# A change to a kernel

A Trainium2 kernel in raw Bass. Each change is traced through the code before it is run; then its result is given, and at the end why.

## The inputs

From the reference program:

~~~python
kernel_name = 'mk_cond_resid_d4_seqx_r2_3b558b'
~~~

The reference program's inputs, by name, type and shape:

~~~text
x: float32 [32, 128, 512]
itok_B_0_2: int32 [32]
itok_B_0_6: int32 [32]
condB_zX: float32 [32]
condB_zY: float32 [32]
condB_zR: float32 [32]
itok_B_0_7: int32 [32]
L0_cond_W1: float32 [512, 128]
L0_cond_b1: float32 [128]
L0_cond_v: float32 [128]
L1_cond_down_w: float32 [8, 512, 128]
L1_cond_down_b: float32 [8, 128]
L1_cond_up_w: float32 [8, 128, 512]
L1_cond_up_b: float32 [8, 512]
L1_cond_ln_g: float32 [8, 512]
L1_cond_ln_b: float32 [8, 512]
L3_cond_W1: float32 [512, 2048]
L3_cond_b1: float32 [2048]
L3_cond_W2: float32 [2048, 384]
L3_cond_b2: float32 [384]
L3_cond_We: float32 [8, 2048, 128]
L3_cond_be: float32 [8, 128]
~~~

## The kernel

This version passes the check below. Parts that the changes do not touch are left out, as marked.

~~~python
from contextlib import ExitStack
import concourse.bass as bass
from concourse import mybir
F32 = mybir.dt.float32
F32R = mybir.dt.float32r
I32 = mybir.dt.int32
BF16 = mybir.dt.bfloat16
ALU = mybir.AluOpType
ACT = mybir.ActivationFunctionType
AX = mybir.AxisListType
P = 128
NSEQ = 32
D = 512
DC = D // P
NPAIR = NSEQ // 2
TOK = 2 * P
HID = 2048
HC = HID // P
SH = 384
EX = 128
NPROF = 8
NEXP = 8
NEG = -1e30
# ... lines 24 to 38 stand in the diff
        def psum(name, shape):
            return ctx.enter_context(nc.psum_tensor(name, shape, F32))
        def sem(name):
            return ctx.enter_context(nc.semaphore(name))
        w1_hi = sb("w1_hi", [P, HC, DC, P], F32R)
# ... lines 44 to 65 stand in the diff
        ub_sb = sb("ub_sb", [P, D])
        lng_sb = sb("lng_sb", [P, D])
        lnb_sb = sb("lnb_sb", [P, D])
# ... lines 69 to 91 stand in the diff
        cnt = sb("cnt", [P, NSEQ])
        rows = sb("rows", [P, 2])
        half = sb("half", [P, 1])
# ... lines 95 to 97 left out
        rden = sb("rden", [P, 2])
# ... lines 99 to 104 stand in the diff
        sc = psum("sc", [P, 2, TOK])
        small = psum("small", [P, 4, P])
        turn = psum("turn", [P, DC, P])
        wide = psum("wide", [P, D])
# ... lines 109 to 115 stand in the diff
        w_in = [sem("w_in0"), sem("w_in1")]
        e_in = [sem(f"e_in{i}") for i in range(ESLOTS)]
        w1_hi_made, w1_lo_made = sem("w1_hi_made"), sem("w1_lo_made")
        w2_hi_made, w2_lo_made = sem("w2_hi_made"), sem("w2_lo_made")
        e_hi_made, e_lo_made = sem("e_hi_made"), sem("e_lo_made")
        xT_in, x_in = sem("xT_in"), sem("x_in")
        dw_in, uw_in = sem("dw_in"), sem("uw_in")
        ub_in, lnb_in, lng_in = sem("ub_in"), sem("lnb_in"), sem("lng_in")
        be_in = sem("be_in")
# ... lines 125 to 138 stand in the diff
        h_done, gelu_made = sem("h_done"), sem("gelu_made")
# ... lines 140 to 146 stand in the diff
            def index(row, k):
                return nc.sync.value_load(idx[0:1, row, bass.ds(k, 1)], min_val=0, max_val=7)
            def load_xT(s):
# ... lines 150 to 164 stand in the diff
            def load_biases(e, k):
                need(sp, xb_made, 2 * k)
                sp.dma_start(ub_sb[:, :], every(ub, e)).then_inc(ub_in, 16)
                sp.dma_start(lnb_sb[:, :], every(lnb, e)).then_inc(lnb_in, 16)
            def load_gain(e, k):
                need(sp, scaled_made, k)
                sp.dma_start(lng_sb[:, :], every(lng, e)).then_inc(lng_in, 16)
            def load_expert_bias(es, p):
                need(sp, res_made, 4 * p)
                for j in range(2):
                    sp.dma_start(be_sb[:, j, :], every(be, es[j])).then_inc(be_in, 16)
            def load_weights(w, es):
# ... lines 177 to 183 stand in the diff
                sp.dma_start(st[:, W1C + EX:W1C + EX + SH], w2[rows_, :]).then_inc(w_in[w % 2], 16)
                for j in range(2):
                    at = W1C + j * (EX + SH)
                    sp.dma_start(st[:, at:at + EX],
                                 we[bass.ds(es[j], 1), rows_, :].rearrange("a p n -> p (a n)")).then_inc(w_in[w % 2], 16)
            def load_experts(p, c, es):
                slot = c % ESLOTS
                if isinstance(p, int) and p == 1 and c < ESLOTS:
                    sp.wait_ge(w1_lo_made, HC)
                    sp.wait_ge(w2_lo_made, HC)
# ... lines 194 to 199 left out
            def store(p):
                for j in range(2):
                    sp.wait_ge(sum_made, 4 * p + 2 * j + 2)
                    sp.dma_start(out[bass.ds(2 * p + j, 1)].rearrange("a p n -> p (a n)"), res[:, j, :]).then_inc(stored, 16)
            def step(p, front, mlp):
                s = p + 1
                more = front and not (isinstance(s, int) and s == NPAIR - 1)
                if mlp:
                    es = [index(1, 2 * p + j) for j in range(2)]
                if mlp and front:
                    es_next = [index(1, 2 * s + j) for j in range(2)]
                if front:
# ... lines 212 to 275 stand in the diff
            with nc.sync.Fori(1, NPAIR - 2) as p:
# ... lines 277 to 280 left out
            sp.wait_ge(stored, 16 * NSEQ)
        @block.gpsimd
        def _(pool):
            def fill(tile, value):
                pool.memset(tile, value).then_inc(masks_made, 1)
# ... lines 286 to 292 stand in the diff
                pool.affine_select(out=tile, in_=tile, compare_op=op, fill=value, base=base,
                                   pattern=[[step_f, n]], channel_multiplier=step_p).then_inc(masks_made, 1)
# ... lines 295 to 341 stand in the diff
                step(p, True, True)
            step(NPAIR - 1, False, True)
        @block.scalar
# ... lines 345 to 351 stand in the diff
                act.wait_ge(e_in[c % ESLOTS], 64 * (p - 1) + 32 * (c // ESLOTS) + 32)
                act.wait_ge(out_done, HC * (p - 1) + 2 * c + 2)
                act.copy(experts_of(w2e_hi, c), estage[:, c % ESLOTS, :, :, :]).then_inc(e_hi_made, 1)
            def step(p, front, mlp):
                s = p + 1
                first = isinstance(p, int) and p == 0
                for t in range(HC):
                    if mlp:
                        n = HC * p + t
                        act.wait_ge(h_done, n + 1)
                        act.activation(h_slot(t), h_slot(t), ACT.Gelu, bias=b1_sb[:, t:t + 1]).then_inc(gelu_made, 1)
# ... lines 363 to 369 stand in the diff
                        for j in range(2):
                            act.activation(prob[:, j, :], prob[:, j, :], ACT.Exp, bias=nmax[:, j:j + 1],
# ... lines 372 to 395 stand in the diff
                        c = t // 2 + 1
                        if c < EPER and not first:
                            split_experts_hi(p, c)
                        if c == EPER and front:
                            split_experts_hi(p + 1, 0)
# ... lines 401 to 408 stand in the diff
                step(p, True, True)
            step(NPAIR - 1, False, True)
        @block.vector
        def _(dve):
            made = [0]
            def table(ins):
                made[0] += 1
# ... lines 416 to 430 stand in the diff
                table(dve.tensor_scalar(nzr[:, :], cnt[:, :], 0.0, None, ALU.is_equal))
                table(dve.tensor_scalar(qb[:, :], cnt[:, :], 1.0, None, ALU.is_equal))
                table(dve.tensor_tensor(cnt[:, :], nzr[:, :], qb[:, :], ALU.add))
# ... lines 434 to 450 stand in the diff
                                  experts_of(w2e_hi, c).bitcast(F32), ALU.subtract).then_inc(e_lo_made, 1)
            def add_residual(p):
                dve.wait_ge(out_done, HC * (p + 1))
                need(dve, res_made, 4 * (p + 1))
                for j, cols, at in ((0, slice(0, SH), EX), (0, slice(SH, D), 0), (1, slice(0, SH), 0), (1, slice(SH, D), SH)):
                    dve.tensor_tensor(res[:, j, cols], acc[j][:, at:at + cols.stop - cols.start], res[:, j, cols],
                                      ALU.add).then_inc(sum_made, 1)
            def step(p, front, mlp):
                s = p + 1
                first = isinstance(p, int) and p == 0
                for t in range(HC):
# ... lines 462 to 475 left out
                    if mlp:
# ... lines 477 to 482 left out
                        dve.tensor_tensor(h_lo[:, t % 2, :], h_slot(t), h_hi[:, t % 2, :].bitcast(F32),
                                          ALU.subtract).then_inc(h_lo_made, 1)
                    if front and t == 1:
                        need(dve, sc_done, s + 1)
                        need(dve, pen_made, 6 * (s + 1))
                        dve.tensor_tensor(prob[:, :, :], sc[:, 1, :].rearrange("p (j n) -> p j n", j=2), prob[:, :, :],
                                          ALU.add).then_inc(ms_made, 1)
                        need(dve, ms_made, s + 1)
# ... lines 491 to 496 stand in the diff
                        need(dve, den_made, s + 1)
# ... lines 498 to 545 stand in the diff
                        c = t // 2 + 1
                        if c < EPER and not first:
# ... lines 548 to 550 left out
                for j in range(2 if front else 0):
                    need(dve, x3T_hi_made, 2 * s + j + 1)
                    dve.tensor_tensor(x3T_lo[:, :, j * P:(j + 1) * P], turned[j],
                                      x3T_hi[:, :, j * P:(j + 1) * P].bitcast(F32), ALU.subtract).then_inc(x3T_lo_made, 1)
            setup()
            step(-1, True, False)
            step(0, True, True)
            with nc.vector.Fori(1, NPAIR - 1) as p:
                step(p, True, True)
# ... lines 560 to 562 left out
        def _(pe):
            def mlp_in(p, t):
                n = HC * p + t
                if isinstance(p, int) and p == 0:
                    pe.wait_ge(w1_lo_made, t + 1)
# ... lines 568 to 575 left out
            def mlp_out(p, t):
# ... lines 577 to 584 left out
                for j in range(2):
                    cols = slice(j * P, j * P + D)
                    for i, (v, w) in enumerate(((h_hi, w2e_hi), (h_hi, w2e_lo), (h_lo, w2e_hi))):
                        last = pe.matmul(acc[j][:, :], v[:, t % 2, j * P:(j + 1) * P], w[:, t, cols],
                                         start=(t == 0 and i == 0), stop=(t == HC - 1 and i == 2))
                last.then_inc(out_done, 1)
            def transposes(dst, src, done):
# ... lines 592 to 597 stand in the diff
                    need(pe, th_made, s)
                    for c in range(DC):
                        last = pe.matmul(sc[:, 0, :], l0_w1_sb[:, c, :], xT_v[:, c, :], start=(c == 0), stop=(c == DC - 1))
                    last.then_inc(hid_done, 1)
# ... lines 602 to 653 stand in the diff
                    if mlp and t == 0 and not (isinstance(p, int) and p == 0):
                        mlp_out(p - 1, HC - 1)
# ... lines 656 to 659 left out
                    if front and t == HC - 1:
                        for j in range(2):
# ... lines 662 to 664 left out
# ... lines 665 to 673 stand in the diff
                step(p, True, True)
# ... lines 675 to 680 stand in the diff
    import numpy as np
    import concourse.bacc as bacc
    from concourse.bass_utils import run_bass_kernel_spmd as run
    def row(name):
        return np.ascontiguousarray(inputs[name]).reshape(1, -1)
    def same(name):
        return np.ascontiguousarray(inputs[name])
    x = same("x")
    arrays = {
# ... lines 690 to 702 stand in the diff
# ... lines 703 to 709 left out
~~~

## The check

Each version is built for the chip and then run in the instruction-level simulator with its race detector on. The run must end, and the outputs must be finite and agree with the reference within bounds. A version can fail by a data race, a semaphore race, a deadlock, NaN or inf, wrong values, a read of memory that it has not written, or a refusal by the build. The simulator fills memory that was never written with NaN and refuses most reads of bytes that still belong to an earlier tile. The race detector takes semaphore waits and drains, with what follows from them, as order. Queue order serves between TensorE's matmuls and transposes, except in the row-tile case below; on another engine it does not order a compute instruction's write after an earlier compute instruction's read, whatever the distance. It also counts as data races, when nothing orders them, two engines on one PSUM bank and 32-partition quadrant, reads included; two matmuls from different row tiles of one tiling mode into one bank and quadrant; and two Pool instructions in which different Q7 cores both read or both write the same 16 partitions, the cores being counted from each operand's start partition. A wait on an engine's compute instruction covers its earlier compute instructions. Most reads of SBUF or PSUM bytes last written under another tensor's name are refused, padding included.

## Change 1, to the kernel above

~~~diff
--- before.py
+++ after.py
@@ -24,15 +24,18 @@
 EPS = 1e-5
 W1C = DC * P
 W2C = EX + SH + EX
-ESLOTS = 4
+ESLOTS = 2
 EPER = HC // 2
-WEIGHTS_EARLY = 8
+WEIGHTS_EARLY = 13
+T_PT, T_POOL, T_TURN, T_DOWN, T_UP, T_LAP = (3, 5), (4, 6), (5, 7), (6, 8), (7, 9), (10, 12)
+T_NORM, T_X2 = (8, 10), (9, 11)
+T_RES = 3
 def need(eng, sem, n):
     if isinstance(n, int) and n <= 0:
         return
     eng.wait_ge(sem, n)
-def build(nc, x, xT, pt, prof, zX, zY, zR, expert, l0_w1, l0_b1, l0_v, dw, db, uw, ub, lng, lnb,
-          w1, b1T, w2, b2, we, be, out):
+def build(nc, x, xT, pt, prof, zXYR, expert, l0_w1, cols_in, dw, db, uw, ub, lng, lnb,
+          w1, w2, b2, we, be, out):
     with ExitStack() as ctx:
         def sb(name, shape, dt=F32):
             return ctx.enter_context(nc.sbuf_tensor(name, shape, dt))
@@ -44,22 +47,25 @@
         w1_lo = sb("w1_lo", [P, HC, DC, P], F32R)
         w2e_hi = sb("w2e_hi", [P, HC, W2C], F32R)
         w2e_lo = sb("w2e_lo", [P, HC, W2C], F32R)
-        stage = sb("stage", [P, 2, W1C + W2C])
-        estage = stage[:, :, :].rearrange("p a n -> p (a n)")[:, 0:ESLOTS * 2 * 2 * EX].rearrange(
-            "p (s h j n) -> p s h j n", s=ESLOTS, h=2, j=2)
+        stage = sb("stage", [P, W1C + W2C])
+        res_stage = sb("res_stage", [P, W1C + W2C])
+        wstage = [stage[:, :], res_stage[:, :]]
+        estage = stage[:, 0:ESLOTS * 2 * 2 * EX].rearrange("p (s h j n) -> p s h j n", s=ESLOTS, h=2, j=2)
+        res = res_stage[:, 0:2 * D].rearrange("p (j n) -> p j n", j=2)
         x3T_hi = sb("x3T_hi", [P, DC, TOK], F32R)
         x3T_lo = sb("x3T_lo", [P, DC, TOK], F32R)
         h_hi = sb("h_hi", [P, 2, TOK], F32R)
         h_lo = sb("h_lo", [P, 2, TOK], F32R)
         x3 = sb("x3", [P, 2, D])
-        res = sb("res", [P, 2, D])
         fm = sb("fm", [P, DC * TOK])
         xT_v = fm[:, :].rearrange("p (c n) -> p c n", c=DC)
         x1T_v = fm[:, :].rearrange("p (j c n) -> p j c n", j=2, c=DC)
         xt = sb("xt", [P, 2, D])
-        ya = sb("ya", [P, D])
-        xb = sb("xb", [P, D])
-        x2 = sb("x2", [P, D + 2])
+        ya = sb("ya", [P, 2, D])
+        wide_hi = sb("wide_hi", [P, D], F32R)
+        wide_lo = sb("wide_lo", [P, D], F32R)
+        side_hi = sb("side_hi", [P, P], F32R)
+        side_lo = sb("side_lo", [P, P], F32R)
         dw_sb = sb("dw_sb", [P, DC, P])
         uw_sb = sb("uw_sb", [P, D])
         db_sb = sb("db_sb", [P, 1])
@@ -69,23 +75,19 @@
         be_sb = sb("be_sb", [P, 2, EX])
         b2_sb = sb("b2_sb", [P, SH])
         th = sb("th", [P, TOK])
-        z = th[:, 0:P]
-        probT = th[:, P:2 * P]
         prob = sb("prob", [P, 2, P])
         l0_w1_sb = sb("l0_w1_sb", [P, DC, P])
         vrep = sb("vrep", [P, P])
         ident = sb("ident", [P, P])
         after = sb("after", [P, P], BF16)
         before = sb("before", [P, P], BF16)
-        lap = sb("lap", [P, P])
-        l0_b1_sb = sb("l0_b1_sb", [P, 1])
-        l0_v_sb = sb("l0_v_sb", [P, 1])
-        b1_sb = sb("b1_sb", [P, HC])
+        lap = sb("lap", [P, P], F32R)
+        cols = sb("cols", [P, HC + 2])
+        b1_sb, l0_b1_sb, l0_v_sb = cols[:, 0:HC], cols[:, HC:HC + 1], cols[:, HC + 1:HC + 2]
         idx = sb("idx", [1, 2, NSEQ], I32)
         pt_i = sb("pt_i", [P, NSEQ], I32)
-        zx = sb("zx", [P, NSEQ])
-        zy = sb("zy", [P, NSEQ])
-        zr = sb("zr", [P, NSEQ])
+        zxyr = sb("zxyr", [P, 3, NSEQ])
+        zx, zy, zr = (zxyr[:, i, :] for i in range(3))
         nzr = sb("nzr", [P, NSEQ])
         qb = sb("qb", [P, NSEQ])
         cp = sb("cp", [P, 3, NSEQ])
@@ -99,6 +101,7 @@
         stats = sb("stats", [P, 6])
         mv = sb("mv", [P, 2])
         vpe = sb("vpe", [P, 1])
+        warm = sb("warm", [P, 1])
         rstd = sb("rstd", [P, 1])
         acc = [psum("acc0", [P, D]), psum("acc1", [P, D])]
         h_ps = [psum("h_ps0", [P, D]), psum("h_ps1", [P, D])]
@@ -109,7 +112,7 @@
         turned = [turn[:, :, :], wide[:, :].rearrange("p (c n) -> p c n", c=DC)]
         def h_slot(t):
             return h_ps[t % 2][:, 0:TOK]
-        consts_in = sem("consts_in")
+        l0_in, par_in, b2_in = sem("l0_in"), sem("par_in"), sem("b2_in")
         idx_in = sem("idx_in")
         masks_made = sem("masks_made")
         tab = sem("tab")
@@ -125,14 +128,16 @@
         hid_done, th_made, sc_done = sem("hid_done"), sem("th_made"), sem("sc_done")
         pen_made, ms_made, nmax_made = sem("pen_made"), sem("ms_made"), sem("nmax_made")
         exp_made, den_made, rden_made = sem("exp_made"), sem("den_made"), sem("rden_made")
-        pT_done, pT_made, pool_done, x1_made = sem("pT_done"), sem("pT_made"), sem("pool_done"), sem("x1_made")
+        pT_done, pool_done, x1_made = sem("pT_done"), sem("pool_done"), sem("x1_made")
+        wide_hi_made, wide_lo_made = sem("wide_hi_made"), sem("wide_lo_made")
+        side_hi_made, side_lo_made = sem("side_hi_made"), sem("side_lo_made")
         xb_made = sem("xb_made")
         x1T_done, x1T_made = sem("x1T_done"), sem("x1T_made")
         down_done, z_made, up_done = sem("down_done"), sem("z_made"), sem("up_done")
         y_made, stats_made, mv_made = sem("y_made"), sem("stats_made"), sem("mv_made")
         eps_set, vpe_made, rstd_made = sem("eps_set"), sem("vpe_made"), sem("rstd_made")
         norm_made, scaled_made = sem("norm_made"), sem("scaled_made")
-        x2_made, pad_made = sem("x2_made"), sem("pad_made")
+        x2_made, edge_made = sem("x2_made"), sem("edge_made")
         nb_made, q_made, u_made = sem("nb_made"), sem("q_made"), sem("u_made")
         v_made, lap_done, x3_made = sem("v_made"), sem("lap_done"), sem("x3_made")
         x3T_done, x3T_hi_made, x3T_lo_made = sem("x3T_done"), sem("x3T_hi_made"), sem("x3T_lo_made")
@@ -140,7 +145,6 @@
         h_hi_made, h_lo_made = sem("h_hi_made"), sem("h_lo_made")
         out_done = sem("out_done")
         res_made, sum_made, stored = sem("res_made"), sem("sum_made"), sem("stored")
-        NCONST = 10
         block = ctx.enter_context(nc.Block())
         @block.sync
         def _(sp):
@@ -150,15 +154,16 @@
                 need(sp, down_done, 2 * s)
                 sp.dma_start(xT_v, xT[:, bass.ds(s * TOK, TOK)].rearrange("(c p) n -> p c n", p=P)).then_inc(xT_in, 16)
             def load_x(s):
-                need(sp, xb_made, 4 * s)
-                need(sp, x1T_done, 2 * s)
+                need(sp, wide_lo_made, 6 * s)
+                need(sp, u_made, 2 * s)
+                need(sp, nb_made, 2 * s)
                 sp.dma_start(xt[:, :, :], x[bass.ds(2 * s, 2)].rearrange("j p n -> p j n")).then_inc(x_in, 16)
             def load_down(e, k):
                 need(sp, z_made, k)
                 sp.dma_start(dw_sb[:, :, :], dw[bass.ds(e, 1)].rearrange("a (c p) n -> p (a c) n", p=P)).then_inc(dw_in, 16)
                 sp.dma_start(db_sb[:, :], db[bass.ds(e, 1)].rearrange("a (p o) -> p (a o)", o=1)).then_inc(dw_in, 16)
-            def load_up(e, k):
-                need(sp, up_done, k)
+            def load_up(e, split_before):
+                need(sp, wide_lo_made, split_before)
                 sp.dma_start(uw_sb[:, :], uw[bass.ds(e, 1)].rearrange("a p n -> p (a n)")).then_inc(uw_in, 16)
             def every(src, e):
                 return src[bass.ds(e, 1)].rearrange("a n -> (a n)").partition_broadcast(P)
@@ -177,7 +182,7 @@
                 if w >= 2:
                     sp.wait_ge(w1_lo_made, w - 1)
                     sp.wait_ge(w2_lo_made, w - 1)
-                st = stage[:, w % 2, :]
+                st = wstage[w % 2]
                 rows_ = slice(w * P, (w + 1) * P)
                 sp.dma_start(st[:, 0:W1C].rearrange("p (c n) -> p c n", c=DC),
                              w1[:, rows_].rearrange("(c p) n -> p c n", p=P)).then_inc(w_in[w % 2], 16)
@@ -212,64 +217,58 @@
                     e1 = index(0, 2 * s + 1)
                 if more:
                     e2 = index(0, 2 * s + 2)
+                first = isinstance(p, int) and p == 0
                 for t in range(HC):
-                    if mlp and t == 1 and not (isinstance(p, int) and p == 0):
+                    if mlp and t == 1 and not first:
                         store(p - 1)
                     if mlp and t % 2 == 0:
-                        c = t // 2 + 5
-                        first = isinstance(p, int) and p == 0
-                        if first and t == 8:
+                        c = t // 2 + 1 + ESLOTS
+                        if first and t == 6:
                             for cc in range(ESLOTS):
                                 load_experts(1, cc, es_next)
-                        if (not first and (c < EPER or front)) or (first and t == 14):
+                        if (not first and (c < EPER or front)) or (first and t == HC - 2):
                             load_experts(p + c // EPER, c % EPER, es if c < EPER else es_next)
+                    if mlp and front and t == 4:
+                        load_expert_bias(es_next, s)
                     if front and t == 5:
                         load_biases(e1, 2 * s + 1)
-                    if mlp and front and t == 6:
-                        load_expert_bias(es_next, s)
-                    if front and t == 7:
+                    if front and t == 6:
                         load_down(e1, 2 * s + 1)
+                        load_up(e1, 6 * s + 3)
                     if front and t == 8:
-                        load_up(e1, 2 * s + 1)
-                    if front and t == 9:
                         load_gain(e1, 2 * s + 1)
-                    if more and t == 11:
+                    if more and t == 9:
                         load_xT(s + 1)
                         load_down(e2, 2 * s + 2)
-                    if more and t == 12:
+                        load_up(e2, 6 * s + 4)
+                        load_biases(e2, 2 * s + 2)
+                    if more and t == 11:
+                        load_gain(e2, 2 * s + 2)
+                    if more and t == 13:
                         load_x(s + 1)
-                        load_up(e2, 2 * s + 2)
-                        load_biases(e2, 2 * s + 2)
-                    if more and t == 13:
-                        load_gain(e2, 2 * s + 2)
-                    if front and not mlp and t % 2 == 1 and t // 2 + 2 < WEIGHTS_EARLY:
-                        load_weights(t // 2 + 2, es_first)
-                    if front and not mlp and t == HC - 1:
-                        for w in range(WEIGHTS_EARLY, WEIGHTS_EARLY + 2):
-                            load_weights(w, es_first)
-                    if mlp and isinstance(p, int) and p == 0 and t + WEIGHTS_EARLY + 2 < HC:
-                        load_weights(t + WEIGHTS_EARLY + 2, es)
+                    if front and not mlp and 2 <= t < WEIGHTS_EARLY + 2:
+                        load_weights(t, es_first)
+                    if first and t == 0:
+                        load_weights(HC - 1, es)
+            load_xT(0)
+            sp.dma_start(l0_w1_sb[:, :, :], l0_w1.rearrange("(c p) n -> p c n", p=P)).then_inc(l0_in, 16)
+            sp.dma_start(cols[:, :], cols_in).then_inc(l0_in, 16)
+            sp.dma_start(pt_i[:, :], pt.rearrange("a n -> (a n)").partition_broadcast(P)).then_inc(par_in, 16)
             sp.dma_start(idx[:, 0, :], prof).then_inc(idx_in, 16)
             sp.dma_start(idx[:, 1, :], expert).then_inc(idx_in, 16)
-            load_xT(0)
-            sp.dma_start(l0_w1_sb[:, :, :], l0_w1.rearrange("(c p) n -> p c n", p=P)).then_inc(consts_in, 16)
-            sp.dma_start(l0_b1_sb[:, :], l0_b1).then_inc(consts_in, 16)
-            sp.dma_start(l0_v_sb[:, :], l0_v).then_inc(consts_in, 16)
-            sp.dma_start(pt_i[:, :], pt.rearrange("a n -> (a n)").partition_broadcast(P)).then_inc(consts_in, 16)
-            for dst, src in ((zx, zX), (zy, zY), (zr, zR)):
-                sp.dma_start(dst[:, :], src.rearrange("a n -> (a n)").partition_broadcast(P)).then_inc(consts_in, 16)
             load_x(0)
-            sp.dma_start(b1_sb[:, :], b1T).then_inc(consts_in, 16)
-            sp.dma_start(b2_sb[:, :], b2.rearrange("a n -> (a n)").partition_broadcast(P)).then_inc(consts_in, 16)
+            sp.dma_start(zxyr[:, :, :].rearrange("p a n -> p (a n)"),
+                         zXYR.rearrange("a n -> (a n)").partition_broadcast(P)).then_inc(par_in, 16)
             sp.wait_ge(idx_in, 32)
             e_first = index(0, 0)
             es_first = [index(1, j) for j in range(2)]
+            load_biases(e_first, 0)
             load_down(e_first, 0)
             load_up(e_first, 0)
-            load_biases(e_first, 0)
+            load_weights(0, es_first)
             load_gain(e_first, 0)
-            for w in range(2):
-                load_weights(w, es_first)
+            load_weights(1, es_first)
+            sp.dma_start(b2_sb[:, :], b2.rearrange("a n -> (a n)").partition_broadcast(P)).then_inc(b2_in, 16)
             load_expert_bias(es_first, 0)
             step(-1, True, False)
             step(0, True, True)
@@ -286,7 +285,8 @@
             fill(ident[:, :], 0.0)
             fill(after[:, :], 0.0)
             fill(before[:, :], 0.0)
-            fill(lap[:, :], 0.0)
+            lap_raw = ya[:, 0, 0:P]
+            fill(lap_raw, 0.0)
             fill(half[:, :], -0.5)
             pool.wait_ge(masks_made, 5)
             def mark(tile, value, base, step_p, step_f, op, n=P):
@@ -295,47 +295,48 @@
             mark(ident[:, :], 1.0, 0, 1, -1, ALU.not_equal)
             mark(after[:, :], 1.0, 0, 1, -1, ALU.is_ge)
             mark(before[:, :], 1.0, 0, -1, 1, ALU.is_ge)
-            mark(lap[:, :], -2.0, 0, 1, -1, ALU.not_equal)
+            mark(lap_raw, -2.0, 0, 1, -1, ALU.not_equal)
             pool.wait_ge(masks_made, 9)
-            mark(lap[:, :], 1.0, -1, 1, -1, ALU.not_equal)
+            mark(lap_raw, 1.0, -1, 1, -1, ALU.not_equal)
             pool.wait_ge(masks_made, 10)
-            mark(lap[:, :], 1.0, 1, 1, -1, ALU.not_equal)
+            mark(lap_raw, 1.0, 1, 1, -1, ALU.not_equal)
             pool.wait_ge(masks_made, 11)
-            mark(lap[:, 0:1], 2.0, -1, 1, 0, ALU.not_equal, 1)
-            mark(lap[:, P - 1:P], 2.0, -(P - 2), 1, 0, ALU.not_equal, 1)
+            pool.wait_ge(masks_made, 12)
+            mark(lap_raw[:, 0:1], 2.0, -1, 1, 0, ALU.not_equal, 1)
+            mark(lap_raw[:, P - 1:P], 2.0, -(P - 2), 1, 0, ALU.not_equal, 1)
+            pool.wait_ge(masks_made, 14)
+            pool.tensor_copy(lap[:, :], lap_raw).then_inc(masks_made, 1)
             def step(p, front, mlp):
                 s = p + 1
                 for t in range(HC):
-                    for j in range(2 if front else 0):
-                        k = 2 * s + j
-                        if t == (4, 10)[j]:
-                            need(pool, x1_made, k + 1)
-                            need(pool, v_made, k)
-                            need(pool, ub_in, 16 * (k + 1))
-                            pool.tensor_tensor(ya[:, :], xt[:, j, :], ub_sb[:, :], ALU.add).then_inc(xb_made, 1)
-                            need(pool, lnb_in, 16 * (k + 1))
-                            pool.tensor_tensor(xb[:, :], xt[:, j, :], lnb_sb[:, :], ALU.add).then_inc(xb_made, 1)
-                        if t == (7, 11)[j]:
-                            need(pool, vpe_made, k + 1)
-                            pool.tensor_tensor(rstd[:, :], vpe[:, :], half[:, :], ALU.pow).then_inc(rstd_made, 1)
-                        if t == (8, 12)[j]:
-                            need(pool, norm_made, k + 1)
-                            need(pool, lng_in, 16 * (k + 1))
-                            pool.tensor_tensor(ya[:, :], ya[:, :], lng_sb[:, :], ALU.mult).then_inc(scaled_made, 1)
-                        if t == (9, 13)[j]:
-                            need(pool, pad_made, k + 1)
-                            pool.tensor_tensor(ya[:, :], x2[:, 0:D], x2[:, 2:D + 2], ALU.add).then_inc(nb_made, 1)
-                            need(pool, q_made, k + 1)
-                            pool.tensor_tensor(xb[:, :], xb[:, :], x2[:, 1:D + 1], ALU.mult).then_inc(u_made, 1)
-                    if mlp and t == 5:
+                    if mlp and t == T_RES:
                         need(pool, stored, 32 * p)
                         need(pool, x3_made, 2 * (p + 1))
                         need(pool, be_in, 32 * (p + 1))
                         if isinstance(p, int) and p == 0:
-                            pool.wait_ge(consts_in, 16 * NCONST - 16)
+                            pool.wait_ge(b2_in, 16)
+                            pool.wait_ge(w1_lo_made, HC)
+                            pool.wait_ge(w2_lo_made, HC)
                         for j in range(2):
                             pool.tensor_tensor(res[:, j, 0:SH], x3[:, j, 0:SH], b2_sb[:, :], ALU.add).then_inc(res_made, 1)
                             pool.tensor_tensor(res[:, j, SH:D], x3[:, j, SH:D], be_sb[:, j, :], ALU.add).then_inc(res_made, 1)
+                    for j in range(2 if front else 0):
+                        k = 2 * s + j
+                        if t == T_POOL[j]:
+                            need(pool, x1_made, k + 1)
+                            need(pool, v_made, k - 1)
+                            need(pool, ub_in, 16 * (k + 1))
+                            pool.tensor_tensor(ya[:, j, :], xt[:, j, :], ub_sb[:, :], ALU.add).then_inc(xb_made, 1)
+                            need(pool, lnb_in, 16 * (k + 1))
+                            need(pool, x3T_done, 2 * s)
+                            need(pool, res_made, 4 * s)
+                            pool.tensor_tensor(x3[:, j, :], xt[:, j, :], lnb_sb[:, :], ALU.add).then_inc(xb_made, 1)
+                        if t == T_UP[j]:
+                            need(pool, vpe_made, k + 1)
+                            pool.tensor_tensor(rstd[:, :], vpe[:, :], half[:, :], ALU.pow).then_inc(rstd_made, 1)
+                        if t == T_X2[j]:
+                            need(pool, x2_made, k + 1)
+                            pool.tensor_tensor(ya[:, j, 1:D - 1], xt[:, j, 0:D - 2], xt[:, j, 2:D], ALU.add).then_inc(nb_made, 1)
             step(-1, True, False)
             step(0, True, True)
             with nc.gpsimd.Fori(1, NPAIR - 1) as p:
@@ -345,7 +346,7 @@
         def _(act):
             def split_weights_hi(w):
                 act.wait_ge(w_in[w % 2], 64 * (w // 2 + 1))
-                st = stage[:, w % 2, :]
+                st = wstage[w % 2]
                 act.copy(w1_hi[:, w, :, :], st[:, 0:W1C].rearrange("p (c n) -> p c n", c=DC)).then_inc(w1_hi_made, 1)
                 act.copy(w2e_hi[:, w, :], st[:, W1C:W1C + W2C]).then_inc(w2_hi_made, 1)
             def split_experts_hi(p, c):
@@ -363,7 +364,6 @@
                     if front and t == 0:
                         need(act, hid_done, s + 1)
                         need(act, sc_done, s)
-                        need(act, up_done, 2 * s)
                         act.activation(th[:, :], sc[:, 0, :], ACT.Tanh, bias=l0_b1_sb[:, 0:1]).then_inc(th_made, 1)
                     if front and t == 1:
                         need(act, nmax_made, s + 1)
@@ -372,24 +372,45 @@
                                            accum_out=esum[:, j:j + 1]).then_inc(exp_made, 1)
                     for j in range(2 if front else 0):
                         k = 2 * s + j
-                        if t == (3, 7)[j]:
+                        if t == T_PT[j]:
+                            need(act, x_in, 16 * (s + 1))
+                            if j == 0:
+                                need(act, lap_done, k)
+                            else:
+                                need(act, pool_done, k)
+                            act.copy(wide_hi[:, :], xt[:, j, :]).then_inc(wide_hi_made, 1)
+                            if j == 0:
+                                need(act, up_done, k)
                             need(act, pT_done, k + 1)
-                            need(act, pool_done, k)
-                            act.copy(probT, small[:, 0, :]).then_inc(pT_made, 1)
-                        if t == (5, 9)[j]:
+                            act.copy(side_hi[:, :], small[:, 0, :]).then_inc(side_hi_made, 1)
+                        if t == T_TURN[j]:
                             need(act, x1T_done, k + 1)
                             act.copy(x1T_v[:, j, :, :], turn[:, :, :]).then_inc(x1T_made, 1)
-                        if t == (6, 10)[j]:
+                        if t == T_DOWN[j]:
+                            need(act, uw_in, 16 * (k + 1))
+                            if j == 0:
+                                need(act, pool_done, k + 2)
+                            else:
+                                need(act, up_done, k)
+                            act.copy(wide_hi[:, :], uw_sb[:, :]).then_inc(wide_hi_made, 1)
                             need(act, down_done, k + 1)
                             need(act, dw_in, 32 * (k + 1))
-                            need(act, up_done, k)
-                            act.activation(z, small[:, 1, :], ACT.Relu, bias=db_sb[:, 0:1]).then_inc(z_made, 1)
-                        if t == (9, 13)[j]:
+                            act.activation(small[:, 1, :], small[:, 1, :], ACT.Relu, bias=db_sb[:, 0:1]).then_inc(z_made, 1)
+                            need(act, z_made, k + 1)
+                            act.copy(side_hi[:, :], small[:, 1, :]).then_inc(side_hi_made, 1)
+                        if t == T_X2[j]:
                             need(act, x2_made, k + 1)
-                            act.activation(xb[:, :], x2[:, 1:D + 1], ACT.Identity, bias=qb[:, bass.ds(k, 1)],
+                            if j == 0:
+                                need(act, up_done, k + 2)
+                            else:
+                                need(act, lap_done, k)
+                            act.copy(wide_hi[:, :], xt[:, j, :]).then_inc(wide_hi_made, 1)
+                            if isinstance(k, int) and k == 0:
+                                act.wait_ge(tab, TAB_OPS)
+                            act.activation(x3[:, j, :], xt[:, j, :], ACT.Identity, bias=qb[:, bass.ds(k, 1)],
                                            scale=nzr[:, bass.ds(k, 1)]).then_inc(q_made, 1)
-                    if front and not mlp and t % 2 == 1:
-                        split_weights_hi(t // 2)
+                    if front and not mlp and 2 <= t < WEIGHTS_EARLY + 2:
+                        split_weights_hi(t - 2)
                     if first and t + WEIGHTS_EARLY < HC:
                         split_weights_hi(t + WEIGHTS_EARLY)
                     if mlp and t % 2 == 0:
@@ -401,8 +422,9 @@
                 for j in range(2 if front else 0):
                     need(act, x3T_done, 2 * s + j + 1)
                     act.copy(x3T_hi[:, :, j * P:(j + 1) * P], turned[j]).then_inc(x3T_hi_made, 1)
-            act.wait_ge(consts_in, 16 * NCONST - 16)
-            act.wait_ge(tab, TAB_OPS)
+            act.wait_ge(masks_made, 5)
+            act.activation(warm[:, :], half[:, :], ACT.Tanh)
+            act.wait_ge(l0_in, 32)
             step(-1, True, False)
             step(0, True, True)
             with nc.scalar.Fori(1, NPAIR - 1) as p:
@@ -416,15 +438,17 @@
                 ins.then_inc(tab, 1)
                 dve.wait_ge(tab, made[0])
             def setup():
-                dve.wait_ge(consts_in, 16 * NCONST - 16)
+                dve.wait_ge(l0_in, 32)
                 table(dve.memset(vrep[:, :], 1.0))
                 table(dve.tensor_scalar(vrep[:, :], vrep[:, :], l0_v_sb[:, 0:1], None, ALU.mult))
+                dve.wait_ge(par_in, 32)
                 table(dve.tensor_copy(cnt[:, :], pt_i[:, :]))
                 table(dve.tensor_scalar(cp[:, 0, :], cnt[:, :], 0.0, NEG, ALU.is_equal, ALU.mult))
                 table(dve.tensor_scalar(cp[:, 1, :], cnt[:, :], 1.0, NEG, ALU.is_equal, ALU.mult))
                 table(dve.tensor_tensor(cp[:, 2, :], cp[:, 0, :], cp[:, 1, :], ALU.add))
                 table(dve.tensor_scalar(cp[:, 2, :], cp[:, 2, :], -1.0, NEG, ALU.mult, ALU.add))
-                dve.wait_ge(masks_made, 13)
+            def setup_counts():
+                dve.wait_ge(masks_made, MASK_OPS)
                 table(dve.tensor_reduce(rows[:, 0:1], after[:, :], AX.X, ALU.add))
                 table(dve.tensor_reduce(rows[:, 1:2], before[:, :], AX.X, ALU.add))
                 table(dve.tensor_scalar(rows[:, :], rows[:, :], -1.0, float(P), ALU.mult, ALU.add))
@@ -434,17 +458,23 @@
                 table(dve.tensor_scalar(cnt[:, :], cnt[:, :], -float(P - 1), float(P - 1), ALU.mult, ALU.add))
                 table(dve.scalar_tensor_tensor(cnt[:, :], nzr[:, :], rows[:, 0:1], cnt[:, :], ALU.mult, ALU.add))
                 table(dve.scalar_tensor_tensor(cnt[:, :], qb[:, :], rows[:, 1:2], cnt[:, :], ALU.mult, ALU.add))
-                table(dve.tensor_scalar(nzr[:, :], zr[:, :], -1.0, None, ALU.mult))
-                table(dve.tensor_scalar(qb[:, :], zr[:, :], 1.0, None, ALU.add))
-                table(dve.scalar_tensor_tensor(qb[:, :], zx[:, :], -2.0, qb[:, :], ALU.mult, ALU.add))
+                table(dve.tensor_scalar(nzr[:, :], zr, -1.0, None, ALU.mult))
+                table(dve.tensor_scalar(qb[:, :], zr, 1.0, None, ALU.add))
+                table(dve.scalar_tensor_tensor(qb[:, :], zx, -2.0, qb[:, :], ALU.mult, ALU.add))
             def split_weights_lo(w):
-                st = stage[:, w % 2, :]
+                st = wstage[w % 2]
                 dve.wait_ge(w1_hi_made, w + 1)
                 dve.tensor_tensor(w1_lo[:, w, :, :], st[:, 0:W1C].rearrange("p (c n) -> p c n", c=DC),
                                   w1_hi[:, w, :, :].bitcast(F32), ALU.subtract).then_inc(w1_lo_made, 1)
                 dve.wait_ge(w2_hi_made, w + 1)
                 dve.tensor_tensor(w2e_lo[:, w, :], st[:, W1C:W1C + W2C], w2e_hi[:, w, :].bitcast(F32),
                                   ALU.subtract).then_inc(w2_lo_made, 1)
+            def split_wide_lo(source, w):
+                need(dve, wide_hi_made, w + 1)
+                dve.tensor_tensor(wide_lo[:, :], source, wide_hi[:, :].bitcast(F32), ALU.subtract).then_inc(wide_lo_made, 1)
+            def split_side_lo(source, v):
+                need(dve, side_hi_made, v + 1)
+                dve.tensor_tensor(side_lo[:, :], source, side_hi[:, :].bitcast(F32), ALU.subtract).then_inc(side_lo_made, 1)
             def split_experts_lo(p, c):
                 dve.wait_ge(e_hi_made, EPER * (p - 1) + c + 1)
                 dve.tensor_tensor(experts_of(w2e_lo, c), estage[:, c % ESLOTS, :, :, :],
@@ -491,6 +521,8 @@
                         need(dve, exp_made, 2 * s)
                         dve.tensor_reduce(nmax[:, :], prob[:, :, :], AX.X, ALU.max, negate=True).then_inc(nmax_made, 1)
                     if front and t == 2:
+                        if not mlp:
+                            setup_counts()
                         need(dve, exp_made, 2 * s + 2)
                         need(dve, x1_made, 2 * s)
                         dve.tensor_tensor(den[:, :], esum[:, :], cnt[:, bass.ds(2 * s, 2)], ALU.mult).then_inc(den_made, 1)
@@ -498,48 +530,60 @@
                         dve.reciprocal(rden[:, :], den[:, :]).then_inc(rden_made, 1)
                     for j in range(2 if front else 0):
                         k = 2 * s + j
-                        if t == (4, 8)[j]:
+                        if t == T_PT[j]:
+                            split_wide_lo(xt[:, j, :], 6 * s + j)
+                            split_side_lo(small[:, 0, :], 4 * s + j)
+                        if t == T_POOL[j]:
                             need(dve, pool_done, k + 1)
                             need(dve, rden_made, s + 1)
-                            need(dve, x_in, 16 * (s + 1))
+                            need(dve, wide_lo_made, 6 * s + j + 1)
                             dve.scalar_tensor_tensor(xt[:, j, :], wide[:, :], rden[:, j:j + 1], xt[:, j, :],
                                                      ALU.mult, ALU.add).then_inc(x1_made, 1)
-                        if t == (7, 11)[j]:
+                        if t == T_DOWN[j]:
+                            split_wide_lo(uw_sb[:, :], 6 * s + 2 + j)
+                            split_side_lo(small[:, 1, :], 4 * s + 2 + j)
+                        if t == T_UP[j]:
                             need(dve, up_done, k + 1)
                             need(dve, xb_made, 2 * k + 1)
-                            dve.tensor_tensor(ya[:, :], wide[:, :], ya[:, :], ALU.add).then_inc(y_made, 1)
+                            dve.tensor_tensor(ya[:, j, :], wide[:, :], ya[:, j, :], ALU.add).then_inc(y_made, 1)
                             need(dve, y_made, k + 1)
-                            dve.bn_stats(stats[:, :], ya[:, :]).then_inc(stats_made, 1)
+                            dve.bn_stats(stats[:, :], ya[:, j, :]).then_inc(stats_made, 1)
                             need(dve, stats_made, k + 1)
                             dve.memset(vpe[:, :], EPS).then_inc(eps_set, 1)
                             dve.bn_aggr(mv[:, :], stats[:, :]).then_inc(mv_made, 1)
                             need(dve, eps_set, k + 1)
                             need(dve, mv_made, k + 1)
                             dve.tensor_tensor(vpe[:, :], mv[:, 1:2], vpe[:, :], ALU.add).then_inc(vpe_made, 1)
-                        if t == (8, 12)[j]:
+                        if t == T_NORM[j]:
                             need(dve, rstd_made, k + 1)
-                            dve.tensor_scalar(ya[:, :], ya[:, :], mv[:, 0:1], rstd[:, 0:1], ALU.subtract,
+                            dve.tensor_scalar(ya[:, j, :], ya[:, j, :], mv[:, 0:1], rstd[:, 0:1], ALU.subtract,
                                               ALU.mult).then_inc(norm_made, 1)
-                        if t == (9, 13)[j]:
+                            need(dve, norm_made, k + 1)
+                            need(dve, lng_in, 16 * (k + 1))
+                            dve.tensor_tensor(ya[:, j, :], ya[:, j, :], lng_sb[:, :], ALU.mult).then_inc(scaled_made, 1)
+                        if t == T_X2[j]:
                             need(dve, scaled_made, k + 1)
                             need(dve, xb_made, 2 * k + 2)
-                            need(dve, lap_done, k)
-                            need(dve, u_made, k)
-                            dve.tensor_tensor(x2[:, 1:D + 1], ya[:, :], xb[:, :], ALU.add).then_inc(x2_made, 1)
+                            need(dve, x1T_done, k + 1)
+                            dve.tensor_tensor(xt[:, j, :], ya[:, j, :], x3[:, j, :], ALU.add).then_inc(x2_made, 1)
                             need(dve, x2_made, k + 1)
-                            dve.tensor_copy(x2[:, 0:D + 2:D + 1], x2[:, 2:D:D - 3]).then_inc(pad_made, 1)
-                        if t == (10, 14)[j]:
+                            dve.tensor_scalar(ya[:, j, 0:D:D - 1], xt[:, j, 1:D - 1:D - 3], 2.0, None,
+                                              ALU.mult).then_inc(edge_made, 1)
+                            split_wide_lo(xt[:, j, :], 6 * s + 4 + j)
+                            need(dve, q_made, k + 1)
+                            dve.tensor_tensor(x3[:, j, :], x3[:, j, :], xt[:, j, :], ALU.mult).then_inc(u_made, 1)
+                        if t == T_LAP[j]:
                             need(dve, u_made, k + 1)
-                            need(dve, res_made, 4 * s)
-                            need(dve, x3T_done, 2 * s)
-                            dve.scalar_tensor_tensor(x3[:, j, :], ya[:, :], zx[:, bass.ds(k, 1)], xb[:, :],
+                            need(dve, edge_made, k + 1)
+                            need(dve, nb_made, k + 1)
+                            dve.scalar_tensor_tensor(x3[:, j, :], ya[:, j, :], zx[:, bass.ds(k, 1)], x3[:, j, :],
                                                      ALU.mult, ALU.add).then_inc(v_made, 1)
                             need(dve, v_made, k + 1)
                             need(dve, lap_done, k + 1)
                             dve.scalar_tensor_tensor(x3[:, j, :], wide[:, :], zy[:, bass.ds(k, 1)], x3[:, j, :],
                                                      ALU.mult, ALU.add).then_inc(x3_made, 1)
-                    if front and not mlp and t % 2 == 1:
-                        split_weights_lo(t // 2)
+                    if front and not mlp and 2 <= t < WEIGHTS_EARLY + 2:
+                        split_weights_lo(t - 2)
                     if first and t + WEIGHTS_EARLY < HC:
                         split_weights_lo(t + WEIGHTS_EARLY)
                     if mlp and t % 2 == 0:
@@ -592,6 +636,10 @@
                 for c in range(DC):
                     last = pe.transpose(dst[:, c, :], src[:, c * P:(c + 1) * P], ident[:, :])
                 last.then_inc(done, 1)
+            def split_product(dst, done):
+                pe.matmul(dst, side_hi[:, :], wide_hi[:, :], start=True, stop=False)
+                pe.matmul(dst, side_hi[:, :], wide_lo[:, :], start=False, stop=False)
+                pe.matmul(dst, side_lo[:, :], wide_hi[:, :], start=False, stop=True).then_inc(done, 1)
             def front_piece(s, t):
                 if t == 0:
                     need(pe, xT_in, 16 * (s + 1))
@@ -602,52 +650,54 @@
                 if t == 1:
                     need(pe, th_made, s + 1)
                     need(pe, ms_made, s)
+                    if isinstance(s, int) and s == 0:
+                        pe.wait_ge(tab, 2)
                     pe.matmul(sc[:, 1, :], vrep[:, :], th[:, :], start=True, stop=True).then_inc(sc_done, 1)
                 for j in range(2):
                     k = 2 * s + j
-                    if t == (3, 7)[j]:
+                    if t == T_PT[j]:
                         need(pe, exp_made, k + 1)
-                        need(pe, z_made, k)
+                        need(pe, side_lo_made, 4 * s + j)
                         pe.transpose(small[:, 0, :], prob[:, j, :], ident[:, :]).then_inc(pT_done, 1)
-                    if t == (4, 8)[j]:
-                        need(pe, pT_made, k + 1)
-                        need(pe, x_in, 16 * (s + 1))
+                    if t == T_POOL[j]:
+                        need(pe, side_lo_made, 4 * s + j + 1)
+                        need(pe, wide_lo_made, 6 * s + j + 1)
                         if j == 0:
                             need(pe, x3T_lo_made, 2 * s)
                         else:
-                            need(pe, y_made, k)
-                        pe.matmul(wide[:, :], probT, xt[:, j, :], start=True, stop=True).then_inc(pool_done, 1)
-                    if t == (5, 9)[j]:
+                            need(pe, x1_made, k)
+                        split_product(wide[:, :], pool_done)
+                    if t == T_TURN[j]:
                         need(pe, x1_made, k + 1)
                         if j == 0:
                             need(pe, x3T_lo_made, 2 * s)
                         else:
                             need(pe, x1T_made, k)
                         transposes(turn, xt[:, j, :], x1T_done)
-                    if t == (6, 10)[j]:
+                    if t == T_DOWN[j]:
                         need(pe, x1T_made, k + 1)
                         need(pe, dw_in, 32 * (k + 1))
-                        need(pe, pT_made, (2 * s + 1, 2 * s + 2)[j])
-                        need(pe, z_made, k)
+                        need(pe, side_lo_made, 4 * s + j + 2)
                         for c in range(DC):
                             last = pe.matmul(small[:, 1, :], dw_sb[:, c, :], x1T_v[:, j, c, :], start=(c == 0),
                                              stop=(c == DC - 1))
                         last.then_inc(down_done, 1)
-                    if t == (7, 11)[j]:
-                        need(pe, z_made, k + 1)
-                        need(pe, uw_in, 16 * (k + 1))
-                        if j == 0:
-                            need(pe, x1_made, k + 1)
-                        else:
-                            need(pe, x3_made, k)
-                        pe.matmul(wide[:, :], z, uw_sb[:, :], start=True, stop=True).then_inc(up_done, 1)
-                    if t == (10, 14)[j]:
-                        need(pe, x2_made, k + 1)
+                    if t == T_UP[j]:
+                        need(pe, side_lo_made, 4 * s + j + 3)
+                        need(pe, wide_lo_made, 6 * s + j + 3)
                         if j == 0:
                             need(pe, x1_made, k + 2)
                         else:
-                            need(pe, y_made, k + 1)
-                        pe.matmul(wide[:, :], lap[:, :], x2[:, 1:D + 1], start=True, stop=True).then_inc(lap_done, 1)
+                            need(pe, y_made, k)
+                        split_product(wide[:, :], up_done)
+                    if t == T_LAP[j]:
+                        need(pe, wide_lo_made, 6 * s + j + 5)
+                        if j == 0:
+                            need(pe, y_made, k + 2)
+                        else:
+                            need(pe, x3_made, k)
+                        pe.matmul(wide[:, :], lap[:, :], wide_hi[:, :], start=True, stop=False)
+                        pe.matmul(wide[:, :], lap[:, :], wide_lo[:, :], start=False, stop=True).then_inc(lap_done, 1)
             def step(p, front, mlp):
                 s = p + 1
                 for t in range(HC):
@@ -665,9 +715,8 @@
                             transposes(turned[j], x3[:, j, :], x3T_done)
                     if mlp and t > 0:
                         mlp_out(p, t - 1)
-            pe.wait_ge(consts_in, 16 * NCONST - 16)
-            pe.wait_ge(masks_made, 13)
-            pe.wait_ge(tab, TAB_OPS)
+            pe.wait_ge(masks_made, MASK_OPS)
+            pe.wait_ge(l0_in, 32)
             step(-1, True, False)
             step(0, True, True)
             with nc.tensor.Fori(1, NPAIR - 1) as p:
@@ -675,6 +724,7 @@
             step(NPAIR - 1, False, True)
             mlp_out(NPAIR - 1, HC - 1)
 TAB_OPS = 19
+MASK_OPS = 15
 def experts_of(w2e, c):
     return w2e[:, 2 * c:2 * c + 2, :].rearrange("p h (b n) -> p h b n", n=EX)[:, :, 0:5:4, :]
 def kernel(**inputs):
@@ -690,13 +740,15 @@
         "x": x,
         "xT": np.ascontiguousarray(x.reshape(NSEQ * P, D).T),
         "pt": row("itok_B_0_2"), "prof": row("itok_B_0_6"),
-        "zX": row("condB_zX"), "zY": row("condB_zY"), "zR": row("condB_zR"),
+        "zXYR": np.concatenate([row("condB_zX"), row("condB_zY"), row("condB_zR")], axis=1),
         "expert": row("itok_B_0_7"),
-        "l0_w1": same("L0_cond_W1"), "l0_b1": same("L0_cond_b1").reshape(P, 1), "l0_v": same("L0_cond_v").reshape(P, 1),
+        "l0_w1": same("L0_cond_W1"),
+        "cols": np.ascontiguousarray(np.concatenate([same("L3_cond_b1").reshape(HC, P), row("L0_cond_b1"),
+                                                     row("L0_cond_v")]).T),
         "dw": same("L1_cond_down_w"), "db": same("L1_cond_down_b"),
         "uw": same("L1_cond_up_w"), "ub": same("L1_cond_up_b"),
         "lng": same("L1_cond_ln_g"), "lnb": same("L1_cond_ln_b"),
-        "w1": same("L3_cond_W1"), "b1T": np.ascontiguousarray(same("L3_cond_b1").reshape(HC, P).T),
+        "w1": same("L3_cond_W1"),
         "w2": same("L3_cond_W2"), "b2": row("L3_cond_b2"),
         "we": same("L3_cond_We"), "be": same("L3_cond_be"),
     }
~~~

### Trace

1. The hunks, in order.
 - Constants: `ESLOTS` 4 to 2, `WEIGHTS_EARLY` 8 to 13, new `T_*` slot tuples; `build` takes merged inputs `zXYR` and `cols_in`.
 - SBUF: `stage` becomes `stage` plus `res_stage`; `res` is a view of `res_stage`; `xb`, `x2`, old `res`, `z`, `probT` go; `ya` becomes two-slot; `wide_hi/lo` and `side_hi/lo` come; `lap` is F32R; `cols`, `zxyr`, `warm` are new.
 - Semaphores: `consts_in` becomes `l0_in`, `par_in`, `b2_in`; `pT_made` and `pad_made` go; `wide_*_made`, `side_*_made`, `edge_made` come.
 - SP: new guards in `load_x`/`load_up`, new order of loads.
 - Pool: `lap_raw = ya[:, 0, 0:P]` is built and copied into `lap`; waits on `masks_made` change; elementwise work moves.
 - ACT: the weight and product splits, `warm`, Relu in PSUM.
 - DVE: `setup_counts`, low-part splits, norm and x2 in new buffers.
 - PE: `split_product`, split `lap` product, starting waits `MASK_OPS` and `l0_in`.
 - Host: `MASK_OPS = 15`, concatenated arrays.

2. Sizes. In floats per partition, removed: `res` 1024, `xb` 512, `x2` 514. Added: `ya` 512 more, `wide_hi/lo` 1024, `side_hi/lo` 256. `stage` was 2 x 1152 and is now 1152 + 1152. The net is a shrinkage of about 1 KiB. `estage` takes 2*2*2*128 = 1024 of 1152, and `res` 1024 of 1152, so both views fit. No space question remains.

3. Merged inputs. `cols` holds 16 columns of b1, one of l0_b1 and one of l0_v; the host concatenates 16 + 1 + 1 rows and transposes, giving [128, 18]. `b1_sb`, `l0_b1_sb`, `l0_v_sb` take 0:16, 16:17, 17:18. `l0_in` receives two DMAs, 32 in all, and `act.wait_ge(l0_in, 32)` and the DVE and PE waits ask for 32. `par_in` receives `pt_i` and `zxyr`, 32, and DVE waits 32. Each wait asks for the full sum, so partial engine increments cannot satisfy it. These close.

4. Pool's mask counter, traced by hand. `fill` and `mark` each end in `.then_inc(masks_made, 1)`.
 - `fill(ident)`, `fill(after)`, `fill(before)`, `fill(lap_raw)`, `fill(half)`: 5. `pool.wait_ge(masks_made, 5)` is met.
 - `mark(ident)`, `mark(after)`, `mark(before)`, `mark(lap_raw, -2.0, ...)`: 9. `pool.wait_ge(masks_made, 9)` is met.
 - `mark(lap_raw, 1.0, -1, ...)`: 10. The wait for 10 is met.
 - `mark(lap_raw, 1.0, 1, ...)`: 11. The wait for 11 is met.
 - Then comes the added line `pool.wait_ge(masks_made, 12)`, with no instruction between it and the wait for 11.
 The value is 11. The next increments are the two column marks, which stand after this wait on the same queue.

5. Does anything else raise `masks_made`? Could a fill be hidden? The hunk header is `-286,7 +285,8`: its eight new lines are three fills, the `lap_raw` assignment, two fills, the wait and the `def mark`. Two unchanged lines of `affine_select` follow at 293 and 294, and the next hunk starts at +295. No line is hidden between. The old code agrees: 5 + 4 + 1 + 1 + 2 = 13, and DVE and PE waited for exactly 13. Printed lines on the other engines only wait on `masks_made` (`act.wait_ge(masks_made, 5)`, and `MASK_OPS` on DVE and PE). The left-out lines are unchanged from a version whose total was 13 by these same instructions; an extra increment there is not shown.

6. Later constants confirm the discrepancy. After the two column marks the count would be 13, yet `pool.wait_ge(masks_made, 14)` follows; after `tensor_copy` it would be 14, yet `MASK_OPS = 15`. All three thresholds, 12, 14 and 15, stand one above what the instructions supply. Even without the wait for 12, the wait for 14 before the copy would not be met, nor PE's for 15.

7. What the other engines do meanwhile.
 - PE begins with `pe.wait_ge(masks_made, MASK_OPS)`, so it needs 15 and never issues a matmul; `hid_done` stays 0.
 - ACT passes 5, runs `warm` from `half` (whose memset is covered by the fifth count), passes `l0_in`, then stops at `need(act, hid_done, s + 1)` with s = 0, asking for 1.
 - DVE runs `setup()` on DMA data; at t = 1 it needs `sc_done` 1 from PE and stops. It does not reach `setup_counts()` at t = 2.
 - SP issues its first loads and both weight tiles, then at t = 2 `load_weights(2, ...)` waits for `w1_lo_made` 1, which only DVE raises after ACT's split. It stops.
 All five engines wait, and none of the awaited increments is ahead of a stopped queue.

8. Could something fail before the hang? The Pool marks on `lap_raw` are separated by full-count waits, so no cross-core exposure arises. `ya` has no other writer before the hang, since `T_POOL` work is behind it. Loads before the stop go to distinct buffers: `load_weights(0)` to `stage`, `load_weights(1)` to `res_stage`; `uw_sb`, `dw_sb` and the biases once each. ACT's `warm` reads `half` after 5. No race appears among these.

9. Does the build refuse something? Pool's `tensor_copy` to F32R reads and writes SBUF, so the Trainium skill's bar on GpSimd touching PSUM is not met. ACT's Relu writes `small` as fp32, a 4-byte dtype, which its PSUM page allows. `split_product` writes 512 fp32 columns, one bank. DVE's `split_side_lo` has a single PSUM input. The edge slice `0:D:D - 1` names 0 and 511, and `1:D - 1:D - 3` names 1 and 510; both are in range. Nothing plain is refused.

10. Later steady-state accesses, such as `res_stage` reuse guarded by `pool.wait_ge(w1_lo_made, HC)` and `w2_lo_made`, are never reached. Whether they are sound does not alter the first failure.

11. Forecast. The certain fault on every schedule is `pool.wait_ge(masks_made, 12)` when only 11 increments precede it and the twelfth stands behind it on the same queue. PE's wait for 15 then holds back every engine. The run should never end: a deadlock.

Verdict before the run: it deadlocks (chance of passing: 3 in 100).

### Result

The version failed with a data race.

~~~text
RaceCondition: Single-core race (core 0)
READ(after) without proper synchronization with prior op WRITE(after) which is Pool instruction #12, but this READ is only synchronized with Pool instructions through #4.
Prior Instruction I-1154 :  PL TensorScalarAffineSelect out=[dt.bfloat16@after_set:[[128, 128], [1, 128]]] in=[R[Pool_val_1065353216_1155], dt.bfloat16@after_set:[[128, 128], [1, 128]]] base=0 pattern=[[-1, 128]] channel_multiplier=1 compare_op=AluOpType.is_ge fill_value=nan  update:S[masks_made]++1
Current Instruction I-1762 : DVE TensorScalarPtr wait:S[tab]>=7 out=[dt.float32@prob_set:[[256, 128], [1, 128]]] in=[dt.bfloat16@after_set:[[128, 128], [1, 128]], dt.float32@cp_set:[[96, 128], [1, 1]]] op0=AluOpType.mult reverse0=False op1=AluOpType.bypass reverse1=False apply_transpose=False is_tensor_scalar_addr=False is_scalar_tensor_tensor=False is_tensor_tensor_scan=False negate_second_output=False  update:S[pen_made]++1
~~~

## Trying a fix

DVE I-1762 multiplies `after` by a `cp` column into `prob`. It waits only for `tab` at 7, the end of `setup()`, while Pool's `affine_select` I-1154 (Pool #12) writes `after`. DVE is ordered through Pool #4 only. The change moved the `masks_made` wait into `setup_counts()` at t = 2, yet `pen_made` is needed at t = 1. The penalty needs the first nine mask operations, so a wait for 9 ends `setup()` and the counts stay deferred. Steps 4 to 6 hold: five fills, four marks, two marks, two columns and a copy make 14, so waits 12, 14 and 15 are one too high. Likewise each of two expert slots now likely takes four loads of 32 per pair, while ACT still adds 64.

~~~diff
--- before.py
+++ after.py
@@ -302,8 +302,7 @@
             mark(lap_raw, 1.0, 1, 1, -1, ALU.not_equal)
             pool.wait_ge(masks_made, 11)
-            pool.wait_ge(masks_made, 12)
             mark(lap_raw[:, 0:1], 2.0, -1, 1, 0, ALU.not_equal, 1)
             mark(lap_raw[:, P - 1:P], 2.0, -(P - 2), 1, 0, ALU.not_equal, 1)
-            pool.wait_ge(masks_made, 14)
+            pool.wait_ge(masks_made, 13)
             pool.tensor_copy(lap[:, :], lap_raw).then_inc(masks_made, 1)
             def step(p, front, mlp):
@@ -351,5 +350,5 @@
                 act.copy(w2e_hi[:, w, :], st[:, W1C:W1C + W2C]).then_inc(w2_hi_made, 1)
             def split_experts_hi(p, c):
-                act.wait_ge(e_in[c % ESLOTS], 64 * (p - 1) + 32 * (c // ESLOTS) + 32)
+                act.wait_ge(e_in[c % ESLOTS], 32 * (EPER // ESLOTS) * (p - 1) + 32 * (c // ESLOTS) + 32)
                 act.wait_ge(out_done, HC * (p - 1) + 2 * c + 2)
                 act.copy(experts_of(w2e_hi, c), estage[:, c % ESLOTS, :, :, :]).then_inc(e_hi_made, 1)
@@ -448,4 +447,5 @@
                 table(dve.tensor_tensor(cp[:, 2, :], cp[:, 0, :], cp[:, 1, :], ALU.add))
                 table(dve.tensor_scalar(cp[:, 2, :], cp[:, 2, :], -1.0, NEG, ALU.mult, ALU.add))
+                dve.wait_ge(masks_made, 9)
             def setup_counts():
                 dve.wait_ge(masks_made, MASK_OPS)
@@ -725,5 +725,5 @@
             mlp_out(NPAIR - 1, HC - 1)
 TAB_OPS = 19
-MASK_OPS = 15
+MASK_OPS = 14
 def experts_of(w2e, c):
     return w2e[:, 2 * c:2 * c + 2, :].rearrange("p h (b n) -> p h b n", n=EX)[:, :, 0:5:4, :]
~~~

The ninth count covers `after` and `before`, and Pool waits for nine before its tenth increment, so DVE's wait is exact. Thresholds 11, 13 and 14 now match the fourteen increments. The expert wait becomes 128 per pair and reaches 1920 at the end. The risk lies in left-out lines: the expert load's guard and increments, and the penalty's reuse of `prob`. The printed guards on `wide_hi`, `side_hi`, `xt` and `ya` close when followed through. Chance of passing: 77 in 100.

The patched version passed the check.

The run confirms that the patched version completes without the race; it was not run on a chip. The wait for 9 cures the fault and holds back only what DVE issues after `setup()`. The reported penalty does not need nine results: it reads `after`, which the seventh operation completes, and 9 is the first count after it at which Pool itself waits. `setup_counts()` still waits for all 14, though 9 would serve. The `e_in` edit infers 32 per load from a left-out line. No run tested it or the recount alone.

## Why change 1 failed

A semaphore wait gives no order to what its own queue issued before it. `tab` counts DVE's own instructions, and none of those counted stood behind a wait for Pool's masks, so it carries no order from them. Before the change `setup()` held `dve.wait_ge(masks_made, 13)`, which put every DVE instruction of `step(-1, True, False)` after all the masks.

A chip would be exposed too: the Trainium skill's overview calls unsynced access by two engines a real hazard. Which side wins there was not run.

The trace in hindsight. Step 7 let DVE run `setup()` and jumped to t = 1. It never asked what runs between them. Step 8 then closed with "No race appears among these" without listing DVE's reads.

The diff showed the wait leaving `setup()` for the `t == 2` block. The need for `pen_made` 6 at t = 1 shows that penalties are made earlier. The printed Pool and ACT steps do not raise it, `cp` is built just before, and `after` and `before` are the masks at hand. That pointed to a likely DVE mask read with no mask wait left ahead of it.

Steps 4 to 6 counted correctly: the wait for 12 with only 11 increments ahead is a real deadlock, and the patched version mends it. The ranking failed because DVE needs nothing from the stalled Pool queue to reach the early read, and the checker stopped there first.

Step 1 recorded `ESLOTS` going from 4 to 2, but no step set the unchanged 64 per pair in ACT's `e_in` wait against it.

To carry over. When a wait moves to a later point on its queue, check every instruction that now stands ahead of it, and those on other queues that were ordered through it, for reads or writes of the data it guarded. When a deadlock is found, check what each other engine can still execute before it stalls. When a slot count changes, recompute every threshold that was written for the old one.
